# A change to a kernel

A Trainium2 kernel in raw Bass. Each change is traced through the code before it is run; then its result is given, and at the end why.

## The inputs

The reference program's inputs, by name, type and shape:

~~~text
L0_attn_x: float32 [2, 1024, 512]
L0_attn_Wqkv: float32 [512, 384]
L0_attn_bqkv: float32 [384]
L0_attn_Wo: float32 [128, 512]
L0_attn_bo: float32 [512]
L0_ffn_gate_qweight: int32 [64, 1376]
L0_ffn_gate_scales: float32 [4, 1376]
L0_ffn_gate_qzeros: int32 [4, 172]
L0_ffn_gate_g_idx: int32 [512]
L0_ffn_up_qweight: int32 [64, 1376]
L0_ffn_up_scales: float32 [4, 1376]
L0_ffn_up_qzeros: int32 [4, 172]
L0_ffn_up_g_idx: int32 [512]
L0_ffn_down_qweight: int32 [172, 512]
L0_ffn_down_scales: float32 [10, 512]
L0_ffn_down_qzeros: int32 [10, 64]
L0_ffn_down_g_idx: int32 [1376]
~~~

## The kernel

This version passes the check below. Parts that the changes do not touch are left out, as marked.

~~~python
from contextlib import ExitStack
import numpy as np
import concourse.bass as bass
from concourse import mybir
F32 = mybir.dt.float32
F32R = mybir.dt.float32r
BF16 = mybir.dt.bfloat16
I32 = mybir.dt.int32
ALU = mybir.AluOpType
ACT = mybir.ActivationFunctionType
AX_X = mybir.AxisListType.X
P = 128
TOKENS, HID, INTER = 2048, 512, 1376
# ... lines 14 to 16 left out
KT = HID // P
NT = -(-INTER // P)
GK, GD = HID // GROUP, INTER // GROUP
HEAD = HID // 4
# ... lines 21 to 29 left out
UNITS = 3 * NT
QSLOTS = 6
# ... lines 32 to 45 left out
def width(i):
    return min(P, INTER - i * P)
def macaron(nc, x, w_qkv, b_qkv, w_o, b_o, packed, scales, zeros, g_idx, ident, shifts, groups, out):
    ctx = ExitStack()
    with ctx:
# ... lines 51 to 53 left out
        def place(name, shape, dtype, offset=None):
            t = nc.alloc_sbuf_tensor_at(name, shape, dtype, offset=at[0] if offset is None else offset)
            if offset is None:
                at[0] += -(-size_of(shape, dtype) // 32) * 32
            return t
        def placer(first, end):
            here = [first]
            def over(name, shape, dtype):
                t = place(name, shape, dtype, here[0])
# ... lines 63 to 66 left out
        wd = place("wd", [P, NT, 2, HID], F32R)
        blk_at = at[0]
        blk = place("blk", [P, 7, 2, 2, ROWS], F32R)
        ring_at = at[0]
        ring = place("ring", [P, 2, 7, 2, 2, P], F32R)
        h2_at = at[0]
        h2_back = place("h2", [P, NT, ROWS], F32)
        hT_at = at[0]
        hT = place("hT", [P, 3, 2, ROWS], F32R)
        tmp_at = at[0]
        p1s = place("p1s", [P, 2, ROWS], F32)
        u2 = place("u2", [P, 2, ROWS], F32)
        g1 = place("g1", [P, 2, ROWS], F32)
        u3 = place("u3", [P, 2, ROWS], F32)
        tmp_end = at[0]
        xn_at = at[0]
        xn = place("xn", [P, 2, RT, HID], F32)
        xres_at = at[0]
        xres = place("xres", [P, RT, HID], F32)
        scratch_end = at[0]
        idt = place("idt", [P, P], F32)
        shift = place("shift", [P, 1], I32)
        grp = place("grp", [P, 4], F32)
        bqkv = place("bqkv", [P, 3], F32)
        stats = place("stats", [P, 2, RT, 6], F32)
        mv = place("mv", [P, 2, RT, 2], F32)
        rstd = place("rstd", [P, 2, RT], F32)
        nmr = place("nmr", [P, 2, RT], F32)
        mhalf = place("mhalf", [P, RT], F32)
        spare = place("spare", [P, 1], F32)
        mx = place("mx", [P, QT], F32)
        nmx = place("nmx", [P, QT], F32)
        sums = place("sums", [P, QT], F32)
        rinv = place("rinv", [P, QT], F32)
        t24_at = at[0]
        t24 = place("t24", [P, 2, 2, P], F32)
        t13_at = at[0]
        tab_d = place("tab_d", [P, HID], BF16)
        oh_d = place("oh_d", [P, D_COLS], BF16)
        assert at[0] <= nc.sbuf_usable_end, at[0]
        blk_f = place("blk_f", [P, 7, 2, 2, ROWS], F32, blk_at)
        wp = place("wp", [P, NT - 1, 4, 2, 2, P], F32R, blk_at)
        wp_last = place("wp_last", [P, 4, 2, 2, INTER - (NT - 1) * P], F32R, blk_at + (NT - 1) * 8 * HID * 2)
        assert blk_at + (NT - 1) * 8 * HID * 2 + 16 * (INTER - (NT - 1) * P) * 4 <= h2_at + ROWS * 4
        over_h2 = placer(h2_at + ROWS * 4, hT_at)
        xn0 = over_h2("xn0", [P, 2, RT, HID], F32)
# ... lines 113 to 118 stand in the diff
        over_xres = placer(xres_at, scratch_end)
        wf = over_xres("wf", [P, 2, HID], F32)
        hs = over_xres("hs", [P, 2, ROWS], F32)
        wi = place("wi", [P, HID], BF16, t24_at)
        t13 = place("t13", [P, 2, 2, P], F32, t13_at)
        over_wp = placer(blk_at + 7 * 8 * HID * 2, h2_at)
        idx = over_wp("idx", [P, HID + D_COLS], I32)
        idf = over_wp("idf", [P, HID + D_COLS], F32)
        def scratch(name, shape, dtype):
            return over_wp(name, shape, dtype)
        SC = GK * INTER // P
        ZP = 16
        ZC = GK * INTER // PACK // ZP
        SP_D, SC_D = 8 * GD, HID // 8
        ZP_D, ZC_D = 4 * GD, HID // PACK // 4
        cuts = []
        for kind, n_p, n_c, z_p, z_c in (("gu", P, 2 * SC, 2 * ZP, ZC), ("d", SP_D, SC_D, ZP_D, ZC_D)):
            cuts.append((
                scratch(f"sc_{kind}", [P, n_c], F32)[0:n_p, :],
                scratch(f"rest_{kind}", [P, n_c], F32)[0:n_p, :],
                scratch(f"rest2_{kind}", [P, n_c], F32)[0:n_p, :],
                scratch(f"parts_{kind}", [P, 3, n_c], BF16)[0:n_p, :, :],
                scratch(f"zq_{kind}", [P, z_c], I32)[0:z_p, :],
                scratch(f"zi_{kind}", [P, z_c, PACK], I32)[0:z_p, :, :],
                scratch(f"zb_{kind}", [P, z_c, PACK], BF16)[0:z_p, :, :]))
# ... lines 144 to 148 left out
        bo = place("bo", [P, HID], F32, blk_at + (S4 * 4 + 1) * ROWS * 4)
# ... lines 150 to 153 left out
        wo = over_ring("wo", [P, 2, HID], F32R)
# ... lines 155 to 158 left out
        osb = over_tmp("osb", [P, 2, HID], F32)
        oT = over_tmp("oT", [P, 2, 2, 2 * P], F32R)
        over_ring = placer(ring_at, h2_at)
        wq_raw = over_ring("wq_raw", [P, KT, 3 * HEAD], F32)
        wo_raw = over_ring("wo_raw", [P, HID], F32)
        ps = ctx.enter_context(nc.psum_tensor("ps", [P, 8, 512], F32))
        LOW = (0, 4, 4, 0)
        Z_BANK, S_BANK = 2, 3
        def product_bank(q, which):
            return LOW[q] + which
        def plain_bank(half, i, m):
            return 2 * (i % 2) + m if half else 4 + m if i == 0 else m
        def down_bank(q, half, r):
            if q == 0 and half:
                return (3, 2, 0, 1)[r]
            return 4 - LOW[q] + r if half == 0 else LOW[q] + (r - 1) % 4
        def turn_at(q, what, kt):
            if q == 2:
                return {A11: (2, 3), A12: (0, 1), A21: (5, 6), A22: (7, 5)}[what][kt]
            return LOW[q] + (A11, A21, A22, A12).index(what)
        TURN_BANK = (2, 3, 0, 1)
        PT_BANK, PV_BANK, OUT_BANK = 2, 0, 1
# ... lines 181 to 186 stand in the diff
        d_small, d_grp, d_cut_gu, d_cut_d, d_idx_gu, d_idx_d, d_bqkv, d_wq, d_wo, d_bo = (
# ... lines 188 to 193 stand in the diff
        d_row = [None] + [sem(f"d_row{t}") for t in range(1, 12)]
        d_res = [sem(f"d_res{n}") for n in range(RT)]
        d_st = [sem(f"d_st{n}") for n in range(RT)]
        s_gate, s_up, s_sz, s_P1, s_P2, s_P6, s_P7, s_P4, s_P3, s_rows, s_down, s_turn = (
            sem(n) for n in ("s_gate", "s_up", "s_sz", "s_P1", "s_P2", "s_P6", "s_P7", "s_P4", "s_P3", "s_rows", "s_down", "s_turn"))
        s_qkv, s_vturn, s_score, s_pturn, s_pv, s_proj = (
            sem(n) for n in ("s_qkv", "s_vturn", "s_score", "s_pturn", "s_pv", "s_proj"))
        s_silu, s_rhi, s_whi, s_th13, s_th24, s_p1, s_g1, s_g2, s_hhi, s_x21, s_xhi, s_shi = (
            sem(n) for n in ("s_silu", "s_rhi", "s_whi", "s_th13", "s_th24", "s_p1", "s_g1", "s_g2", "s_hhi", "s_x21", "s_xhi", "s_shi"))
        s_ahi, s_qhi, s_qkvhi, s_exp, s_phi, s_ohi, s_out = (
            sem(n) for n in ("s_ahi", "s_qhi", "s_qkvhi", "s_exp", "s_phi", "s_ohi", "s_out"))
        s_unp, s_int, s_wf, s_tab, s_oh, s_h, s_rlo, s_t13, s_tlo13 = (
            sem(n) for n in ("s_unp", "s_int", "s_wf", "s_tab", "s_oh", "s_h", "s_rlo", "s_t13", "s_tlo13"))
        s_u2, s_u3, s_c22, s_c21, s_u1, s_h1, s_hlo, s_sum, s_bn, s_var, s_nmr, s_half, s_xsum, s_xlo, s_slo34 = (
            sem(n) for n in ("s_u2", "s_u3", "s_c22", "s_c21", "s_u1", "s_h1", "s_hlo", "s_sum", "s_bn", "s_var", "s_nmr", "s_half",
                             "s_xsum", "s_xlo", "s_slo34"))
        s_alo, s_qkvlo, s_max, s_nmx, s_plo, s_olo, s_rinv, s_last = (
            sem(n) for n in ("s_alo", "s_qkvlo", "s_max", "s_nmx", "s_plo", "s_olo", "s_rinv", "s_last"))
        s_cst, s_cut, s_ohd, s_rstd, s_wlo, s_t24, s_tlo24, s_h2, s_slo12, s_qlo, s_xb, s_att = (
            sem(n) for n in ("s_cst", "s_cut", "s_ohd", "s_rstd", "s_wlo", "s_t24", "s_tlo24", "s_h2", "s_slo12", "s_qlo", "s_xb", "s_att"))
        s_ln = [sem(f"s_ln{t}") for t in range(12)]
        def f32(ap):
            return ap.bitcast(F32)
# ... lines 217 to 230 left out
        def summed_lo(q, what, kt):
            mine = [s for s in (LOW_TILES if q % 2 else LOW_HALVES) if (s[0] in (S1, S2)) == (what in (S1, S2))]
            return 4 * (q - 1) + mine.index((what, kt)) + 1
        PLAIN_USES = tuple((half, i) for half in range(2) for i in range(NT))
        USES = tuple((0, i) for i in range(NT - 1)) + ((1, 0), (1, 1), (0, NT - 1)) + tuple((1, i) for i in range(2, NT))
        def use(q, half, i):
            return len(USES) * q + (USES if q else PLAIN_USES).index((half, i))
        def unit(u):
            return u % 3, u // 3
        def unit_view(u, flat):
            m, i = unit(u)
            if m == 2:
                return flat[0:width(i), :]
            return flat.rearrange("p (b k c) -> p b k c", b=2, k=2)[:, :, :, 0:width(i)]
        def plain(i):
            return wp_last[:, :, :, :, :] if i == NT - 1 else wp[:, i, :, :, :, :]
        def unit_weights(u, half):
            m, i = unit(u)
            return wd[0:width(i), i, half, :] if m == 2 else plain(i)[:, 2 * m:2 * m + 2, half, :, :]
        q_count = [0] * QSLOTS
        q_ready = []
        for n in range(UNITS):
# ... lines 253 to 258 stand in the diff
            return t[:, :, :, 0:width(i)]
        def ordinal(q, i):
            return NT * (q - 1) + i
        def slot_of(n):
            return (n + 1) % 2
        B_KEPT, ALL_KEPT = 32, 48
        def row_tiles(dram, first):
            return dram[first:first + ROWS, :].rearrange("(r p) c -> p r c", p=P)
        def flat(ap, n_cols):
            return ap.rearrange("g n -> (g n)").rearrange("(p c) -> p c", c=n_cols)
        def spread(indices):
            return indices.rearrange("(o n) -> o n", o=1).to_broadcast([FOLD, indices.shape[0]])
        def table(eng, m, at_row=0):
            if m == 2:
                (_, _, _, parts, _, _, zb), dst, g, done = cuts[1], tab_d, GD, d_tab[3 if at_row else 2]
            else:
                (_, _, _, parts, _, _, zb), dst, g, done, at_row = cuts[0], tab_gu, GK, d_tab[m], FOLD * m
                parts, zb = parts[:, :, m * SC:(m + 1) * SC], zb[m * ZP:(m + 1) * ZP, :, :]
            for j in range(3):
                eng.dma_start(dst[at_row + j * g:at_row + (j + 1) * g, :], parts[:, j, :]).then_inc(done, 16)
            row = at_row + Z_ROW
            eng.dma_start(dst[row:row + g, :], zb.rearrange("p c j -> p (c j)")).then_inc(done, 16)
        def maker(eng, semaphore):
# ... lines 282 to 295 left out
        def unpack_zeros(eng, step, sc, rest, rest2, parts, zq, zi, zb):
            step(*(lambda j=j: eng.tensor_scalar(zi[:, :, j], zq, BITS * j, 15, ALU.logical_shift_right, ALU.bitwise_and)
                   for j in range(PACK)))
            step(lambda: eng.tensor_scalar(zb.rearrange("p c j -> p (c j)"), zi.rearrange("p c j -> p (c j)"),
                                           1.0, None, ALU.add))
# ... lines 301 to 304 left out
        def one_hot(eng, step, cols, which, dst):
            step(lambda: eng.scalar_tensor_tensor(out=dst, in0=idf[:, cols], scalar=grp[:, which:which + 1], in1=dst,
                                                  op0=ALU.is_equal, op1=ALU.add))
        GU_COLS, DOWN_COLS = slice(0, HID), slice(HID, HID + D_COLS)
# ... lines 309 to 314 left out
        def _(sp):
# ... lines 316 to 329 left out
            def load_units(units):
                for u in units:
                    if u >= UNITS:
                        return
                    m, i = unit(u)
                    s = u % QSLOTS
                    if u >= QSLOTS:
                        sp.wait_ge(s_int, u - QSLOTS + 1)
                    for k in range(1 if m == 2 else KT):
                        if m == 2:
                            rows = packed[2][i * 16:i * 16 + width(i) // PACK, :]
                            dst = qs[:, s, :, :].rearrange("p k c -> p (k c)")[0:width(i), :]
                        else:
                            rows = packed[m][k * 16:(k + 1) * 16, i * P:i * P + width(i)]
                            dst = qs[:, s, k, 0:width(i)]
                        n_rows, n_cols = rows.shape
                        src = rows.rearrange("r (o c) -> r o c", o=1).to_broadcast([n_rows, PACK, n_cols])
                        sp.dma_start(dst, src).then_inc(d_q[s], 16)
            def kept(i, parts):
                side = wsaved[i].rearrange("p a (h c) -> p a h c", c=P)[:, parts, :, 0:width(i)]
                return side.rearrange("p a h c -> p (a h c)") if width(i) == P else side.rearrange("p a h c -> p (a h) c")
            def as_kept(i, chip):
                chip = f32(chip)
                return chip.rearrange("p a h k c -> p (a h k c)" if width(i) == P else "p a h k c -> p (a h k) c")
            def save_plain(i):
# ... lines 355 to 360 stand in the diff
                sp.wait_ge(s_tlo24, j + 1)
                sp.dma_start(kept(i, slice(P5, P3)), as_kept(i, t_blocks(i))).then_inc(d_kept[i], 16)
            def load_block(n):
                i = n % NT
                if n < NT:
                    sp.wait_ge(d_kept[i], ALL_KEPT)
                for part, parts in enumerate((slice(0, 4), slice(4, 7))):
                    if n == NT + 2 and part == 0:
                        sp.wait_ge(s_P7, n - 1)
                    elif n >= 2 and n not in (NT, NT + 1):
                        sp.wait_ge((s_P2, s_P3)[part], n - 1)
                    chip = ring[:, slot_of(n), parts, :, :, 0:width(i)]
                    sp.dma_start(as_kept(i, chip), kept(i, parts)).then_inc(d_ring[slot_of(n)][part], 16)
            (sc_gu, _, _, _, zq_gu, _, _), _ = cuts
            for m in range(2):
                sp.dma_start(sc_gu[:, m * SC:(m + 1) * SC], flat(scales[m], SC)).then_inc(d_cut_gu, 16)
            for m in range(2):
                sp.dma_start(zq_gu[m * ZP:(m + 1) * ZP, :], flat(zeros[m], ZC)).then_inc(d_cut_gu, 16)
            sp.dma_start(grp[:, :], groups).then_inc(d_grp, 16)
            sp.dma_start(idt[:, :], ident).then_inc(d_small, 16)
            sp.dma_start(shift[:, :], shifts).then_inc(d_small, 16)
            load_units([0])
            sp.wait_ge(s_cut, CUT_STEPS)
            sp.wait_ge(s_tab, ZERO_STEPS)
            table(sp, 1)
            load_units([1, 2])
            sp.wait_ge(s_cut, 2 * CUT_STEPS)
            sp.wait_ge(s_tab, 2 * ZERO_STEPS)
# ... lines 389 to 411 stand in the diff
                sp.wait_ge(d_kept[i], ALL_KEPT)
            load_block(0)
            load_block(1)
            store_rows(1, stream, ROWS)
            def finish_pair(q, src, dst):
                k = 2 * q + (4 if q >= 2 else 0)
                first = (q % 2) * SEQ
                store_rows(2 * q, dst, first)
                load_residual(k + 1, src, first + ROWS)
                store_rows(2 * q + 1, dst, first + ROWS)
            load_residual(2, x, SEQ)
            for n in range(NT - 2):
                if n == 0:
                    sp.wait_ge(s_turn, turned(1, A12, 1))
                    stored(0)
                    load_rows(4, stream, 0)
                    stored(1)
                    load_rows(5, stream, ROWS)
                load_block(n + 2)
            sp.wait_ge(s_P3, NT - 1)
            sp.dma_start(wq_raw[:, :, :], w_qkv.rearrange("(k p) c -> p k c", p=P)).then_inc(d_wq, 16)
            sp.dma_start(wo_raw[:, :], w_o).then_inc(d_wo, 16)
            sp.wait_ge(s_P3, NT)
            sp.dma_start(bo[:, :], b_o.rearrange("(o n) -> o n", o=1).to_broadcast([P, HID])).then_inc(d_bo, 16)
# ... lines 436 to 491 left out
        def _(pe):
            def product(q, which, bank, slot, i, onto=False):
                w = width(i)
# ... lines 495 to 516 left out
            def down(q, half, i):
                e = use(q, half, i)
                w = width(i)
# ... lines 520 to 527 left out
                mm.then_inc(s_down, 1)
# ... lines 529 to 537 left out
            def plain_product(half, i, m, kts=range(KT), by_tile=False):
                w, x_of = width(i), (xT0, xT1)[half]
                for k in kts:
                    if by_tile:
                        pe.wait_ge(s_rlo, k + 1)
                    mm = passes(ps[0:w, plain_bank(half, i, m), :], lambda h: plain(i)[:, 2 * m + k // 2, h, k % 2, :],
# ... lines 544 to 546 left out
            def scales_zeros(u):
                if u >= UNITS:
                    return
                m, i = unit(u)
                w = width(i)
                if u:
# ... lines 553 to 556 left out
                    pe.wait_ge(s_wf, u)
# ... lines 558 to 568 left out
            def plain_top():
# ... lines 570 to 598 left out
                pe.wait_ge(s_wf, UNITS)
# ... lines 600 to 603 left out
                pe.wait_ge(s_wlo, UNITS)
# ... lines 605 to 871 left out
            pair(2, 1)
            bottom(2)
            pair(3)
            bottom(3)
        @block.scalar
        def _(act):
            def copy(dst, src):
                return act.activation(dst, src, ACT.Copy)
            def ln_apply(t, tiles=range(RT)):
                act.wait_ge(s_nmr, {0: 1, 2: 2, 3: 3}[t])
                for r in tiles:
                    act.activation(x_rows(t)[:, r, :], x_rows(t)[:, r, :], ACT.Identity, bias=nmr[:, t % 2, r:r + 1],
                                   scale=rstd[:, t % 2, r:r + 1]).then_inc(s_ln[t], 1)
            def rows_hi(t):
                for k in range(KT):
                    act.wait_ge(s_turn, KT * t + k + 1)
                    bank = TURN_BANK[k] if t else 4 + k
                    copy((xT0, xT1)[t][:, 0, k, :], ps[:, bank, :]).then_inc(s_rhi, 1)
            def w_hi(u):
                if u >= UNITS:
                    return
                act.wait_ge(s_wf, u + 1)
# ... lines 894 to 905 stand in the diff
                act.wait_ge(s_h, e + 1)
                if e >= 3:
                    act.wait_ge(s_down, e - 2)
                copy(hT[0:w, e % 3, 0, :], hidden(i)[0:w, :] if half else hs[0:w, i % 2, :]).then_inc(s_hhi, 1)
            def plain_top():
                w_hi(1)
                for i in range(NT):
                    w = width(i)
                    act.wait_ge(s_gate, i + 1)
                    if i >= 2:
                        act.wait_ge(s_hlo, i - 1)
                    act.activation(hs[0:w, i % 2, :], ps[0:w, plain_bank(0, i, 0), :], ACT.Silu).then_inc(s_silu, 1)
                    for u in (2, 3) if i == 0 else (3 * i + 3,):
                        w_hi(u)
                    plain_hi(0, i)
                    w_hi(3 * i + 4)
                    w_hi(3 * i + 5)
            def plain_bottom():
                for i in range(NT):
                    w = width(i)
                    if i == NT - 1:
                        act.wait_ge(s_up, 2 * NT)
                    act.wait_ge(s_gate, NT + i + 1)
                    if i == NT - 4:
                        act.wait_ge(d_kept[NT - 1], ALL_KEPT)
                    act.activation(hidden(i)[0:w, :], ps[0:w, plain_bank(1, i, 0), :], ACT.Silu).then_inc(s_silu, 1)
                    if i:
# ... lines 933 to 940 stand in the diff
                copy(blk_f[:, S3, 1, kt, :], ps[:, turn_at(q, A21, kt), :]).then_inc(s_x21, 1)
            def x_hi(q, what, kt):
                act.wait_ge(s_turn, turned(q, what, kt))
                copy(blk[:, what, 0, kt, :], ps[:, turn_at(q, what, kt), :]).then_inc(s_xhi, 1)
            def sum_hi(q, what, kt):
                act.wait_ge(s_xsum, summed(q, what, kt))
                if q == 2 and what == S4 and kt == 1:
                    act.wait_ge(s_xb, 2 * QT)
                copy(blk[:, what, 0, kt, :], blk_f[:, what, 1, kt, :]).then_inc(s_shi, 1)
            def first_out(n):
                act.wait_ge(s_P1, n + 1)
                if n >= 2:
                    act.wait_ge(s_c21, n - 1)
                w = width(n % NT)
                copy(p1s[0:w, n % 2, :], ps[0:w, product_bank(n // NT + 1, 0), :]).then_inc(s_p1, 1)
            def silu_top(n):
                act.wait_ge(s_P2, n + 1)
                if n >= 2:
                    act.wait_ge(s_h1, n - 1)
                if n == NT:
                    act.wait_ge(s_att, 2 * QT - 2)
                w = width(n % NT)
                act.activation(g1[0:w, n % 2, :], ps[0:w, product_bank(n // NT + 1, 0), :], ACT.Silu).then_inc(s_g1, 1)
            def silu_bottom(n):
                i = n % NT
                act.wait_ge(s_c21, n + 1)
                act.activation(hidden(i)[0:width(i), :], hidden(i)[0:width(i), :], ACT.Silu).then_inc(s_g2, 1)
            def top_hi(q, i):
                e, n, w = use(q, 0, i), ordinal(q, i), width(i)
                act.wait_ge(s_h1, n + 1)
                if e >= 3:
                    act.wait_ge(s_down, e - 2)
                copy(hT[0:w, e % 3, 0, :], u2[0:w, n % 2, :]).then_inc(s_hhi, 1)
            def bottom_hi(q, i):
                if q == 0:
                    plain_hi(1, i)
                    return
                e, w = use(q, 1, i), width(i)
                act.wait_ge(s_h2, ordinal(q, i) + 1)
                act.wait_ge(s_down, e - 2)
# ... lines 981 to 1142 left out
        def _(dve):
            def minus(dst, a, b):
                return dve.tensor_tensor(out=dst, in0=a, in1=b, op=ALU.subtract)
            def plus(dst, a, b):
                return dve.tensor_tensor(out=dst, in0=a, in1=b, op=ALU.add)
# ... lines 1148 to 1154 left out
            def ln_var(t):
# ... lines 1156 to 1161 left out
                dve.tensor_scalar(rstd[:, t % 2, :], mv[:, t % 2, :, 1], EPS, None, ALU.add).then_inc(s_var, 1)
# ... lines 1163 to 1171 left out
            def x_sum(q, what, kt):
# ... lines 1173 to 1177 left out
                if what == S1:
                    dve.wait_ge(s_x21, copied(q, kt))
                    plus(dst, turned_tile(A22), a21).then_inc(s_xsum, 1)
                elif what == S3:
                    dve.wait_ge(s_xsum, summed(q, S1, kt))
                    minus(dst, turned_tile(A11), a21).then_inc(s_xsum, 1)
                elif what == S2:
                    dve.wait_ge(s_xsum, summed(q, S1, kt))
                    minus(dst, blk_f[:, S1, 1, kt, :], turned_tile(A11)).then_inc(s_xsum, 1)
                else:
                    dve.wait_ge(s_xsum, summed(q, S2, kt))
                    minus(dst, turned_tile(A12), blk_f[:, S2, 1, kt, :]).then_inc(s_xsum, 1)
            def x_sum_split(what, kt):
# ... lines 1191 to 1195 left out
                if what == S2:
                    dve.wait_ge(s_xsum, summed(2, S1, kt))
                    minus(dst, blk_f[:, S1, 1, kt, :], high).then_inc(s_half, 1)
                    dve.wait_ge(s_half, half)
                    minus(dst, dst, low).then_inc(s_xsum, 1)
                elif what == S4:
                    dve.wait_ge(s_xsum, summed(2, S2, kt))
                    minus(dst, high, blk_f[:, S2, 1, kt, :]).then_inc(s_half, 1)
                    dve.wait_ge(s_half, half)
                    plus(dst, dst, low).then_inc(s_xsum, 1)
                else:
                    dve.wait_ge(s_xsum, summed(2, S1, kt))
                    minus(dst, high, dst).then_inc(s_half, 1)
                    dve.wait_ge(s_half, half)
                    plus(dst, dst, low).then_inc(s_xsum, 1)
            def x_lo(q, what, kt):
                dve.wait_ge(s_xhi, split(q, what, kt))
                minus(blk[:, what, 1, kt, :], ps[:, turn_at(q, what, kt), :], f32(blk[:, what, 0, kt, :])).then_inc(s_xlo, 1)
            def sum_lo(q, what, kt):
                dve.wait_ge(s_shi, summed(q, what, kt))
                minus(blk[:, what, 1, kt, :], blk_f[:, what, 1, kt, :], f32(blk[:, what, 0, kt, :])).then_inc(s_slo34, 1)
            def rows_lo(t):
                dst = (xT0, xT1)[t]
                for k in range(KT):
                    bank = TURN_BANK[k] if t else 4 + k
                    dve.wait_ge(s_rhi, KT * t + k + 1)
                    minus(dst[:, 1, k, :], ps[:, bank, :], f32(dst[:, 0, k, :])).then_inc(s_rlo, 1)
            def unpack(u):
                if u >= UNITS:
                    return
                s = u % QSLOTS
                dve.wait_ge(d_q[s], q_ready[u])
                flat = unit_view(u, qs[:, s, :, :].rearrange("p k c -> p (k c)"))
                dve.tensor_scalar(flat, flat, shift[0:flat.shape[0], 0:1], 15, ALU.logical_shift_right,
                                  ALU.bitwise_and).then_inc(s_unp, 1)
            def dequantise(u, unpack_next=True):
                if u >= UNITS:
                    return
                flat = unit_view(u, qs[:, u % QSLOTS, :, :].rearrange("p k c -> p (k c)"))
                dve.wait_ge(s_unp, u + 1)
                dve.wait_ge(s_sz, u + 1)
                minus(unit_view(u, wi[:, :]), flat, unit_view(u, ps[:, Z_BANK, :])).then_inc(s_int, 1)
# ... lines 1238 to 1243 stand in the diff
                    unpack(u + 1)
            def plain_lo(half, i):
                e, w = use(0, half, i), width(i)
                dve.wait_ge(s_hhi, e + 1)
                minus(hT[0:w, e % 3, 1, :], hidden(i)[0:w, :] if half else hs[0:w, i % 2, :], f32(hT[0:w, e % 3, 0, :]))\
                    .then_inc(s_hlo, 1)
            def plain_top():
                dequantise(1)
                dve.wait_ge(s_ohd, 2)
                one_hot(dve, hots, DOWN_COLS, 1, oh_d[:, :])
                for i in range(NT):
                    w = width(i)
                    for u in (2, 3, 4) if i == 0 else (3 * i + 3,):
                        dequantise(u)
                    dve.wait_ge(s_up, i + 1)
                    dve.wait_ge(s_silu, i + 1)
                    dve.tensor_tensor(out=hs[0:w, i % 2, :], in0=hs[0:w, i % 2, :], in1=ps[0:w, plain_bank(0, i, 1), :],
                                      op=ALU.mult).then_inc(s_h, 1)
                    if i:
                        dequantise(3 * i + 4)
                    if i == 2:
                        ln_stats(1)
                    if i == 4:
                        ln_var(1)
                    if i == 6:
                        ln_apply(1)
# ... lines 1270 to 1285 stand in the diff
                dve.wait_ge(s_th13, j + 1)
                minus(t_blocks(i)[:, 0:4:2, 1, :, :], t, f32(t_blocks(i))[:, 0:4:2, 0, :, :]).then_inc(s_tlo13, 1)
            def plain_bottom():
                for i in range(NT):
                    w = width(i)
                    dve.wait_ge(s_up, NT + i + 1)
                    dve.wait_ge(s_silu, NT + i + 1)
                    dve.tensor_tensor(out=hidden(i)[0:w, :], in0=hidden(i)[0:w, :], in1=ps[0:w, plain_bank(1, i, 1), :],
                                      op=ALU.mult).then_inc(s_h, 1)
                    if i:
                        first_blocks_lo(i - 1)
                    first_blocks(i)
                    if i in (1, 2, 4, 5):
                        ln_stats(2 if i < 3 else 3, (0, 1) if i in (1, 4) else (2, 3))
                    if i in (2, 5):
# ... lines 1301 to 1308 stand in the diff
                dve.wait_ge(s_p1, n + 1)
                dve.wait_ge(s_P6, n + 1)
                plus(u2[0:w, n % 2, :], ps[0:w, product_bank(n // NT + 1, 1), :], p1s[0:w, n % 2, :]).then_inc(s_u2, 1)
            def up_bottom(n):
                w, q = width(n % NT), n // NT + 1
                if n >= 2:
                    dve.wait_ge(s_h2, n - 1)
                dve.wait_ge(s_P7, n + 1)
                plus(u3[0:w, n % 2, :], ps[0:w, product_bank(q, 1), :], p1s[0:w, n % 2, :]).then_inc(s_u3, 1)
                dve.wait_ge(s_u3, n + 1)
                plus(u3[0:w, n % 2, :], ps[0:w, product_bank(q, 2), :], u3[0:w, n % 2, :]).then_inc(s_c22, 1)
            def gate_bottom(n):
                i = n % NT
                w = width(i)
                dve.wait_ge(s_P4, n + 1)
                plus(hidden(i)[0:w, :], ps[0:w, product_bank(n // NT + 1, 1), :], p1s[0:w, n % 2, :]).then_inc(s_c21, 1)
            def up_top(n):
                w = width(n % NT)
                dve.wait_ge(s_P3, n + 1)
                plus(u2[0:w, n % 2, :], ps[0:w, product_bank(n // NT + 1, 2), :], u2[0:w, n % 2, :]).then_inc(s_u1, 1)
                dve.wait_ge(s_u1, n + 1)
                dve.wait_ge(s_g1, n + 1)
                dve.tensor_tensor(out=u2[0:w, n % 2, :], in0=u2[0:w, n % 2, :], in1=g1[0:w, n % 2, :], op=ALU.mult)\
                    .then_inc(s_h1, 1)
            def top_lo(q, i):
                e, n, w = use(q, 0, i), ordinal(q, i), width(i)
                dve.wait_ge(s_hhi, e + 1)
                minus(hT[0:w, e % 3, 1, :], u2[0:w, n % 2, :], f32(hT[0:w, e % 3, 0, :])).then_inc(s_hlo, 1)
            def bottom_lo(q, i):
                if q == 0:
                    plain_lo(1, i)
                    return
                e, w = use(q, 1, i), width(i)
                dve.wait_ge(s_hhi, e + 1)
                minus(hT[0:w, e % 3, 1, :], hidden(i)[0:w, :], f32(hT[0:w, e % 3, 0, :])).then_inc(s_hlo, 1)
            def residual(q, half):
                g = 2 * q + half
                k = g + (4 if q >= 2 else 0)
                for r in range(RT):
                    if r < RT - 1:
                        dve.wait_ge(s_rows, (RT - 1) * g + r + 1)
                    else:
                        dve.wait_ge(s_down, use(q, half, NT - 1) + 1)
                    dve.wait_ge(d_res[r], 16 * (k + 1))
                    dve.scalar_tensor_tensor(out=xres[:, r, :], in0=ps[:, down_bank(q, half, r), :], scalar=0.5, in1=xres[:, r, :],
                                             op0=ALU.mult, op1=ALU.add).then_inc(s_sum, 1)
# ... lines 1355 to 1395 left out
            def t_lo(a, kts):
                dst = x_turned(a)
                for k in kts:
                    dve.wait_ge(s_ahi, KT * a + k + 1)
                    minus(dst[:, 1, k, :], ps[:, TURN_BANK[k], :], f32(dst[:, 0, k, :])).then_inc(s_alo, 1)
# ... lines 1401 to 1433 left out
            def p_lo(b, j):
                m, g = QT * b + j, j // 2
                for half in range(2):
                    dve.wait_ge(s_phi, 2 * m + half + 1)
                    at_ = (slice(4 * half, 4 * half + 4), slice((j % 2) * P, (j % 2 + 1) * P))
                    minus(pT[:, g % 2, 1, at_[0], at_[1]], ps[:, PT_BANK + half, :].rearrange("p (k c) -> p k c", k=4),
# ... lines 1440 to 1443 left out
            def total(b, j):
# ... lines 1445 to 1448 left out
                dve.scalar_tensor_tensor(out=xres[:, j % RT, :], in0=ps[:, out_bank(b, j), :], scalar=rinv[:, j:j + 1],
                                         in1=xres[:, j % RT, :], op0=ALU.mult, op1=ALU.add).then_inc(s_last, 1)
            def qk_lo(a, j, dst):
# ... lines 1452 to 1454 left out
                dve.scalar_tensor_tensor(out=dst[:, 1, cols], in0=ps[:, (Q_BANK, K_BANK)[j][half], :], scalar=bqkv[:, j:j + 1],
                                         in1=f32(dst[:, 0, cols]), op0=ALU.add, op1=ALU.subtract).then_inc(s_qkvlo, 1)
            def v_lo(a):
# ... lines 1458 to 1460 left out
                minus(v[:, 1, rows_, :].rearrange("p c d -> p (c d)"), ps[:, VT_BANK[half], :],
                      f32(v[:, 0, rows_, :]).rearrange("p c d -> p (c d)")).then_inc(s_qkvlo, 1)
            def heads_out(b, g):
                dve.wait_ge(s_ohi, 4 * b + g + 1)
                minus(oT[:, g % 2, 1, :], ps[:, PV_BANK, 0:2 * P], f32(oT[:, g % 2, 0, :])).then_inc(s_olo, 1)
# ... lines 1466 to 1525 left out
                    sum_lo(2, what, kt)
            up_bottom(NT)
            gate_bottom(NT)
            up_top(NT)
            top_lo(2, 0)
            pair(2, 1)
            bottom(2)
            pair(3)
            bottom(3)
        @block.gpsimd
        def _(pool):
            def minus(dst, a, b):
                return pool.tensor_tensor(out=dst, in0=a, in1=b, op=ALU.subtract)
            def deviation(t):
                pool.wait_ge(s_var, 2 * (t + 1))
                pool.tensor_tensor(out=rstd[:, t % 2, :], in0=rstd[:, t % 2, :], in1=mhalf[:, :], op=ALU.pow).then_inc(s_rstd, 1)
            def ln_apply(t, tiles=range(RT)):
                pool.wait_ge(s_rstd, t + 1)
                for r in tiles:
                    pool.tensor_scalar(x_rows(t)[:, r, :], x_rows(t)[:, r, :], mv[:, t % 2, r, 0:1], rstd[:, t % 2, r:r + 1],
                                       ALU.subtract, ALU.mult).then_inc(s_ln[t], 1)
            def w_lo(u):
                pool.wait_ge(s_whi, u + 1)
# ... lines 1549 to 1565 stand in the diff
                pool.wait_ge(s_shi, summed(q, what, kt))
                pool.wait_ge(s_xsum, summed(q, S2 if what == S1 else S4, kt))
                minus(blk[:, what, 1, kt, :], blk_f[:, what, 1, kt, :], f32(blk[:, what, 0, kt, :])).then_inc(s_slo12, 1)
            def hidden_bottom(n):
                i = n % NT
                w = width(i)
                pool.wait_ge(s_g2, n + 1)
                pool.wait_ge(s_c22, n + 1)
                pool.tensor_tensor(out=hidden(i)[0:w, :], in0=hidden(i)[0:w, :], in1=u3[0:w, n % 2, :], op=ALU.mult).then_inc(s_h2, 1)
            def pair(q):
                t = {1: 4, 2: 10}.get(q)
                for i in range(NT):
                    if t and i in (4, 7):
                        deviation(t + (i == 7))
                        ln_apply(t + (i == 7))
                    hidden_bottom(ordinal(q, i))
            def bottom(q):
                for kt in range(2):
                    for what in (S1, S2):
                        sum_lo(q + 1, what, kt)
            _, (sc_d, _, _, _, zq_d, _, _) = cuts
            pool.dma_start(sc_d, flat(scales[2], SC_D)).then_inc(d_cut_d, 16)
# ... lines 1588 to 1603 left out
            for u in range(UNITS):
# ... lines 1605 to 1613 left out
            for k in range(KT):
                pool.wait_ge(s_qhi, k + 1)
                minus(wq[:, 1, k, :], wq_raw[:, k, :], f32(wq[:, 0, k, :])).then_inc(s_qlo, 1)
            pool.wait_ge(s_qhi, KT + 1)
            minus(wo[:, 1, :], wo_raw[:, :], f32(wo[:, 0, :])).then_inc(s_qlo, 1)
            pool.wait_ge(d_bo, 16)
            def add_bias(b, tiles):
                for j in tiles:
                    r = j % RT
                    pool.wait_ge(d_res[r], 16 * (5 + 2 * b + j // RT))
                    pool.tensor_tensor(out=xres[:, r, :], in0=xres[:, r, :], in1=bo[:, :], op=ALU.add).then_inc(s_xb, 1)
            def total(b, j):
                pool.wait_ge(s_out, QT * b + j + 1)
                pool.tensor_tensor(out=xres[:, j % RT, :], in0=xres[:, j % RT, :], in1=osb[:, j % 2, :], op=ALU.add)\
# ... lines 1628 to 1649 left out
def kernel(**inputs):
# ... lines 1651 to 1654 left out
    def take(name, a):
        a = np.ascontiguousarray(a)
        arrays[name] = a
        return nc.dram_tensor(name, a.shape, mybir.dt.from_np(a.dtype), kind="ExternalInput").ap()
# ... lines 1659 to 1664 left out
    out = nc.dram_tensor("out_0", (TOKENS, HID), F32, kind="ExternalOutput").ap()
# ... lines 1666 to 1672 left out
~~~

## The check

Each version is built for the chip and then run in the instruction-level simulator with its race detector on. The run must end, and the outputs must be finite and agree with the reference within bounds. A version can fail by a data race, a semaphore race, a deadlock, NaN or inf, wrong values, a read of memory that it has not written, or a refusal by the build. The simulator fills memory that was never written with NaN and refuses most reads of bytes that still belong to an earlier tile.

## Change 1, to the kernel above

~~~diff
--- before.py
+++ after.py
@@ -113,6 +113,7 @@
         tab_gu = over_h2("tab_gu", [P, INTER], BF16)
         oh_gu = over_h2("oh_gu", [P, HID], BF16)
         t_last = place("t_last", [P, 4, 2, 2, INTER - (NT - 1) * P], F32R, h2_at + ROWS * 4)
+        full = place("full", [P, 2, 4, 2, P], F32, hT_at)
         xT0 = place("xT0", [P, 2, KT, ROWS], F32R, xn_at)
         xT1 = place("xT1", [P, 2, KT, ROWS], F32R, tmp_at)
         qs = place("qs", [P, QSLOTS, KT, P], I32, tmp_at)
@@ -181,6 +182,7 @@
         Q_BANK, K_BANK, V_BANK, VT_BANK = (5, 1), (6, 4), (4, 0), (7, 0)
         QKV_ORDER = ((2, 0, 1), (1, 2, 0))
         wsaved = nc.dram_tensor("wsaved", [NT, P, 7, 4 * P], F32, kind="Internal").ap()
+        wfull = nc.dram_tensor("wfull", [NT, P, 2, HID], F32, kind="Internal").ap()
         stream = nc.dram_tensor("stream", [2 * TOKENS, HID], F32, kind="Internal").ap()
         def sem(name):
             return ctx.enter_context(nc.semaphore(name))
@@ -188,6 +190,8 @@
             sem(n) for n in ("d_small", "d_grp", "d_cut_gu", "d_cut_d", "d_idx_gu", "d_idx_d", "d_bqkv", "d_wq", "d_wo", "d_bo"))
         d_q = [sem(f"d_q{n}") for n in range(QSLOTS)]
         d_tab = [sem(f"d_tab{n}") for n in range(4)]
+        d_full = [sem(f"d_full{n}") for n in range(2)]
+        d_back = [sem(f"d_back{n}") for n in range(2)]
         d_kept = [sem(f"d_kept{n}") for n in range(NT)]
         d_ring = [[sem(f"d_ring{n}{part}") for part in range(2)] for n in range(2)]
         d_x0 = [sem(f"d_x0{n}") for n in range(RT)]
@@ -253,6 +257,12 @@
             q_count[n % QSLOTS] += 16 * (1 if n % 3 == 2 else KT)
             q_ready.append(q_count[n % QSLOTS])
         T_ORDER = (NT - 1,) + tuple(range(NT - 1))
+        def full_slot(j):
+            return 1 - j % 2
+        def full_blocks(j):
+            return full[:, full_slot(j), :, :, 0:width(T_ORDER[j])]
+        def full_saves(u):
+            return 16 * len([v for v in range(u % 2, u, 2) if v % 3 < 2])
         def t_blocks(i):
             return t_last[:, :, :, :, :] if i == NT - 1 else plain(i)
         def fp32_t(t, i):
@@ -355,6 +365,22 @@
                 sp.wait_ge(s_wlo, 3 * i + 2)
                 sp.dma_start(kept(i, slice(P1, P2 + 1)), as_kept(i, plain(i)[:, 0:2, :, :, :])).then_inc(d_kept[i], 16)
                 sp.dma_start(kept(i, slice(P3, P3 + 1)), as_kept(i, plain(i)[:, 3:4, :, :, :])).then_inc(d_kept[i], 16)
+            def save_full(u):
+                m, i = unit(u)
+                if m < 2:
+                    sp.wait_ge(s_wf, u + 1)
+                    sp.dma_start(unit_view(u, wfull[i, :, m, :]), unit_view(u, wf[:, u % 2, :])).then_inc(d_full[u % 2], 16)
+            def load_full(j):
+                i = T_ORDER[j]
+                if j < 2:
+                    sp.wait_ge(s_down, NT if full_slot(j) else NT - 1)
+                else:
+                    sp.wait_ge(s_t13, j - 1)
+                    sp.wait_ge(s_t24, 2 * (j - 1))
+                for n in range(2):
+                    sp.wait_ge(d_full[n], full_saves(UNITS + 1 - n))
+                sp.dma_start(full_blocks(j).rearrange("p b k c -> p (b k) c"),
+                             wfull[i].rearrange("p m (b c) -> p (m b) c", c=P)[:, :, 0:width(i)]).then_inc(d_back[full_slot(j)], 16)
             def save_t(j):
                 i = T_ORDER[j]
                 sp.wait_ge(s_tlo13, j + 1)
@@ -389,23 +415,29 @@
             table(sp, 2)
             load_units([3, 4, 5])
             load_rows(1, x, ROWS)
-            load_units([6, 7])
             table(sp, 2, FOLD)
             sp.dma_start(bqkv[:, :], b_qkv.rearrange("(j p) -> p j", p=P), allow_slow_non_contiguous=True).then_inc(d_bqkv, 16)
-            load_units([8, 9])
-            for i in range(NT):
-                save_plain(i)
-                load_units((3 * i + 10, 3 * i + 11, 3 * i + 12))
+            for u in range(UNITS):
+                save_full(u)
+                load_units([u + QSLOTS])
+                if u >= 4 and u % 3 == 1:
+                    save_plain(u // 3 - 1)
+            save_plain(NT - 1)
             sp.wait_ge(s_up, NT)
             load_rows(2, x, 2 * ROWS)
             sp.wait_ge(s_wlo, UNITS)
             sp.wait_ge(s_hlo, NT)
             load_residual(0, x, 0)
+            load_full(0)
+            load_full(1)
             load_rows(3, x, 3 * ROWS)
+            load_full(2)
             save_t(0)
             store_rows(0, stream, 0)
             load_residual(1, x, ROWS)
             for j in range(1, NT):
+                if j + 2 < NT:
+                    load_full(j + 2)
                 save_t(j)
             sp.wait_ge(s_up, 2 * NT)
             for i in (NT - 4, NT - 3, NT - 2, NT - 1):
@@ -894,12 +926,12 @@
                 copy(unit_weights(u, 0), unit_view(u, wf[:, u % 2, :])).then_inc(s_whi, 1)
             def t_blocks_hi(j):
                 i = T_ORDER[j]
-                act.wait_ge(s_t13, 3 * j + 3)
+                act.wait_ge(s_t13, j + 1)
                 if i < NT - 1:
                     act.wait_ge(s_up, NT + i + 1)
                     act.wait_ge(d_kept[i], B_KEPT)
                 copy(t_blocks(i)[:, 0:4:2, 0, :, :], fp32_t(t13, i)).then_inc(s_th13, 1)
-                act.wait_ge(s_t24, 4 * j + 4)
+                act.wait_ge(s_t24, 2 * j + 2)
                 copy(t_blocks(i)[:, 1:4:2, 0, :, :], fp32_t(t24, i)).then_inc(s_th24, 1)
             def plain_hi(half, i):
                 e, w = use(0, half, i), width(i)
@@ -933,8 +965,11 @@
                         t_blocks_hi(i - 1)
                     if i in (5, 6, 8, 9):
                         ln_apply(2 if i < 7 else 3, (0, 1) if i in (5, 8) else (2, 3))
-                    if i in (3, 4):
-                        plain_hi(1, i - 3)
+                    if i == 3:
+                        plain_hi(1, 0)
+                act.wait_ge(s_t13, NT - 1)
+                act.wait_ge(s_t24, 2 * (NT - 1))
+                plain_hi(1, 1)
                 t_blocks_hi(NT - 1)
             def x21(q, kt):
                 act.wait_ge(s_turn, turned(q, A21, kt))
@@ -1238,6 +1273,8 @@
                 dve.wait_ge(s_int, u + 1)
                 if u >= 2:
                     dve.wait_ge(s_wlo, u - 1)
+                    if (u - 2) % 3 < 2:
+                        dve.wait_ge(d_full[u % 2], full_saves(u))
                 dve.tensor_tensor(out=unit_view(u, wf[:, u % 2, :]), in0=unit_view(u, wi[:, :]),
                                   in1=unit_view(u, ps[:, S_BANK, :]), op=ALU.mult).then_inc(s_wf, 1)
                 if unpack_next:
@@ -1270,16 +1307,12 @@
                     plain_lo(0, i)
                     dequantise(3 * i + 5)
             def first_blocks(j):
-                i = T_ORDER[j]
-                t, b = fp32_t(t13, i), f32(plain(i))
+                b = full_blocks(j)
                 if j:
-                    dve.wait_ge(s_t24, 4 * j - 3)
+                    dve.wait_ge(s_t24, 2 * j - 1)
                     dve.wait_ge(s_tlo13, j)
-                minus(t, b[:, 2:4, 0, :, :], b[:, 0:4:2, 0, :, :]).then_inc(s_t13, 1)
-                dve.wait_ge(s_t13, 3 * j + 1)
-                plus(t, t, b[:, 2:4, 1, :, :]).then_inc(s_t13, 1)
-                dve.wait_ge(s_t13, 3 * j + 2)
-                minus(t, t, b[:, 0:4:2, 1, :, :]).then_inc(s_t13, 1)
+                dve.wait_ge(d_back[full_slot(j)], 16 * (j // 2 + 1))
+                minus(fp32_t(t13, T_ORDER[j]), b[:, 2:4, :, :], b[:, 0:4:2, :, :]).then_inc(s_t13, 1)
             def first_blocks_lo(j):
                 i = T_ORDER[j]
                 t = fp32_t(t13, i)
@@ -1301,8 +1334,9 @@
                         ln_var(2 if i < 3 else 3)
                     if i in (4, 7):
                         ln_shift(2 if i < 5 else 3)
-                    if i in (4, 5):
-                        plain_lo(1, i - 4)
+                    if i == 4:
+                        plain_lo(1, 0)
+                plain_lo(1, 1)
                 first_blocks_lo(NT - 1)
             def middle(n):
                 w = width(n % NT)
@@ -1549,17 +1583,13 @@
                 minus(unit_weights(u, 1), unit_view(u, wf[:, u % 2, :]), f32(unit_weights(u, 0))).then_inc(s_wlo, 1)
             def second_blocks(j):
                 i = T_ORDER[j]
-                t1, t, b = fp32_t(t13, i), fp32_t(t24, i), f32(plain(i))
+                t1, t, b = fp32_t(t13, i), fp32_t(t24, i), full_blocks(j)
                 if j:
                     pool.wait_ge(s_tlo24, j)
-                pool.wait_ge(s_t13, 3 * j + 3)
-                minus(t[:, 0, :, :], b[:, 3, 0, :, :], t1[:, 0, :, :]).then_inc(s_t24, 1)
-                pool.wait_ge(s_t24, 4 * j + 1)
-                pool.tensor_tensor(out=t[:, 0, :, :], in0=t[:, 0, :, :], in1=b[:, 3, 1, :, :], op=ALU.add).then_inc(s_t24, 1)
-                pool.wait_ge(s_t24, 4 * j + 2)
-                minus(t[:, 1, :, :], b[:, 1, 0, :, :], t[:, 0, :, :]).then_inc(s_t24, 1)
-                pool.wait_ge(s_t24, 4 * j + 3)
-                pool.tensor_tensor(out=t[:, 1, :, :], in0=t[:, 1, :, :], in1=b[:, 1, 1, :, :], op=ALU.add).then_inc(s_t24, 1)
+                pool.wait_ge(s_t13, j + 1)
+                minus(t[:, 0, :, :], b[:, 3, :, :], t1[:, 0, :, :]).then_inc(s_t24, 1)
+                pool.wait_ge(s_t24, 2 * j + 1)
+                minus(t[:, 1, :, :], b[:, 1, :, :], t[:, 0, :, :]).then_inc(s_t24, 1)
                 pool.wait_ge(s_th24, j + 1)
                 minus(t_blocks(i)[:, 1:4:2, 1, :, :], t, f32(t_blocks(i))[:, 1:4:2, 0, :, :]).then_inc(s_tlo24, 1)
             def sum_lo(q, what, kt):
~~~

### Trace

1. Hunks in order.
- `full`: 2·4·2·128·4 = 8192 B per partition, placed at `hT_at`.
- New DRAM tensor `wfull` [11, P, 2, 512].
- New semaphores `d_full[2]`, `d_back[2]`.
- Helpers `full_slot`, `full_blocks`, `full_saves`.
- SP functions `save_full` (reads `wf`, writes `wfull`) and `load_full` (reads `wfull`, writes `full`).
- SP schedule: unit loads, saves and three early `load_full` calls are interleaved differently.
- ACT: `t_blocks_hi` thresholds become j+1 and 2j+2; `plain_hi(1, 1)` moves after the loop behind two waits.
- DVE: `dequantise` waits on `d_full`; `first_blocks` is one subtraction from `full`; `plain_lo(1, 1)` moves.
- Pool: `second_blocks` has two subtractions from `full`.

2. Overlay on `hT`. `hT` is three slots of 2·512·4 = 4096 B, so `full` slot 0 is `hT` slot 0, `full` slot 1 is `hT` slot 1, and `hT` slot 2 is free of it. Top uses are e = 0..10. Slot 1 is last used by e = 10 and slot 0 by e = 9. `load_full(0)` takes slot 1 and waits `s_down` >= 11; `load_full(1)` takes slot 0 and waits >= 10. SP has also waited `s_hlo` >= NT. Those lines close the entry.

3. Exit from the overlay. `plain_hi(1, 0)` has e = 11, slot 2, so i == 3 is harmless. `plain_hi(1, 1)` has e = 12, slot 0. The last user of `full` slot 0 is j = 9. The waits `s_t13` >= 10 and `s_t24` >= 20 cover both readers of j = 9. e = 13 takes slot 1, last held by j = 10; ACT has by then passed `t_blocks_hi(10)`, which waits 11 and 22. Closed.

4. Layout. A gate or up unit is viewed as (b, k, c) with b = k = 2, stored at `wfull[i, :, m, :]`. The load merges (m b) into 8 rows of 128 columns, so row 4m + 2b + k arrives at `full[2m + b, k]`, the order of `plain(i)[:, 2 * m:2 * m + 2, half, k]`. For i = 10 both sides use 96 columns, so no unwritten columns are read. The save at width 96 has b and k mergeable, leaving partition, row, column. `minus` of blocks 2:4 and 0:4:2 gives [P, 2, 2, w], matching `t13`; the two Pool results equal the old hi+lo formulas up to rounding.

5. Counts of the T chain. `s_t13` rises by 1 per j, `s_t24` by 2. `first_blocks(j)` waits 2j-1, the first Pool increment of j-1, the only Pool reader of `t13`. `second_blocks` waits 2j+1 before using `t[:, 0]`. `load_full(j)` waits j-1 and 2(j-1), hence both readers of j-2. First: j = 2 waits 1 and 2; middle: j = 6 waits 5 and 10; last: j = 10 waits 9 and 18. `d_back` for j = 10 must reach 96, and slot 1 has six loads (0, 2, 4, 6, 8, 10). Each load follows the consumption of its predecessor on that semaphore, so increments do not mix.

6. Counts of `d_full`. Even saves are 17 units less 6 with v % 3 == 2, giving 11; odd saves are 16 less 5, giving 11. Both totals in `load_full` are 176. Can two saves share a semaphore in flight? The write of unit u+2 waits for u's save whenever u % 3 < 2, and the next same-parity save waits `s_wf` beyond that. No.

7. SP loop and deadlock. At u, `load_units([u + 6])` waits `s_int` >= u+1, already implied by `s_wf` for gate and up units. `save_plain(u // 3 - 1)` waits `s_wlo` >= u-2; at u = 4 that is 2, at u = 16 it is 14, at u = 31 it is 29. `dequantise(u)` needs the save of u-2, which needs `s_wf` >= u-1, already given. No cycle appears there. `load_full(0)` needs `s_down` = 11, whose printed inputs are top-half only; the PE issue lines are left out. `load_full(2)` needs j = 0, which of the `load_full` calls needs only `load_full(0)`; `save_t(0)` follows. No cycle is visible.

8. Removed reads of `plain(i)`. ACT still waits `s_up` >= NT+i+1 and `d_kept[i]` >= 32 before overwriting it, and the saves behind `d_kept` follow `s_wlo`. DVE and Pool write the low parts only after `s_th13` or `s_th24`. `t_last` starts at `h2_at + ROWS * 4`, where `wp_last` has ended, so writing it overwrites no `plain(i)`. Closed.

9. The new DMA reads `wf`; who guards its end of life? `over_xres = placer(xres_at, scratch_end)` puts `wf` at the start of `xres`. One slot is 512·4 = 2048 B, so `wf[:, 0, :]` is `xres[:, 0, :]` and `wf[:, 1, :]` is `xres[:, 1, :]`. During the unit loop the DVE wait protects reuse. The last saves are u = 30 (slot 0) and u = 31 (slot 1, 31 % 3 = 1). `dequantise(32)` waits `full_saves(32)` on `d_full[0]`, which includes 30, so slot 0 is covered. Slot 1 would be covered by unit 33, which does not exist.

10. Does another line cover save 31? SP issues it, then `save_plain(NT - 1)`, waits `s_up` NT, calls `load_rows(2, ...)`, waits `s_wlo` >= UNITS and `s_hlo` >= NT, then calls `load_residual(0, x, 0)`. `s_wlo` = 33 proves Pool finished reading `wf`, and `s_hlo` = 11 that DVE finished reading `hs`; neither is raised by, or after a wait on, save 31. The wait `d_full[1]` >= 176 stands in `load_full(0)`, one statement after `load_residual(0)`. The body of `load_residual` is left out, but the diff does not touch it, so it cannot name the new `d_full`.

11. Does the shared SP queue order the pair? The Trainium skill's page "DMA: Bandwidth & Descriptors" says that nothing orders DMAs across the 16 engines and that the completion semaphore is the ordering a kernel author has. Its same-engine guarantee about finished reads does not extend to other engines. So the read of `wf` slot 1 by save 31 and the residual's write of `xres[:, 1, :]` have no proven order. The long time between them makes wrong bytes unlikely, but is not an ordering.

12. Semaphore total: the printed names plus four stay under the 256 on the core, of which some are reserved. The placed `full` adds no space, as it lies inside `hT`.

13. Weighing. Counts, layouts and the `hT` overlay close. The open fault is the last odd save's read of `wf` against the first residual load, missing its wait on every schedule. The forecast is a data race on SBUF. The remaining doubt is whether the detector treats two DMAs of one queue as ordered for a read followed by a write.

Verdict before the run: it fails with a data race (chance of passing: 30 in 100).

### Result

The version passed the check. It also gave the right result on a Trainium2 chip.

## Why change 1 passed

A near version deadlocked:

~~~text
DeadlockException: Deadlock detected!
simulate(): machine quiescent with 64 timeline(s) still parked — deadlock:
  core 0 I-182: parked on SemWait { wait: SyncWait { sync_type: semaphore, id: 200, ant_name: Some("s_int"), wait_mode: sem_ge_imm, wait_value: Some(4), wait_reg: None }, receive_overhead_ns: 0 }
  core 0 I-5551: parked on SemWait { wait: SyncWait { sync_type: semaphore, id: 201, ant_name: Some("s_wf"), wait_mode: sem_ge_imm, wait_value: Some(3), wait_reg: None }, receive_overhead_ns: 8 }
[cut]
~~~

From that version to this one:

~~~diff
--- before.py
+++ after.py
@@ -366,7 +366,7 @@
                 sp.dma_start(kept(i, slice(P1, P2 + 1)), as_kept(i, plain(i)[:, 0:2, :, :, :])).then_inc(d_kept[i], 16)
                 sp.dma_start(kept(i, slice(P3, P3 + 1)), as_kept(i, plain(i)[:, 3:4, :, :, :])).then_inc(d_kept[i], 16)
-            def save_full(i):
-                for m in range(2):
-                    u = 3 * i + m
+            def save_full(u):
+                m, i = unit(u)
+                if m < 2:
                     sp.wait_ge(s_wf, u + 1)
                     sp.dma_start(unit_view(u, wfull[i, :, m, :]), unit_view(u, wf[:, u % 2, :])).then_inc(d_full[u % 2], 16)
@@ -416,12 +416,12 @@
             load_units([3, 4, 5])
             load_rows(1, x, ROWS)
-            load_units([6, 7])
             table(sp, 2, FOLD)
             sp.dma_start(bqkv[:, :], b_qkv.rearrange("(j p) -> p j", p=P), allow_slow_non_contiguous=True).then_inc(d_bqkv, 16)
-            load_units([8, 9])
-            for i in range(NT):
-                save_full(i)
-                save_plain(i)
-                load_units((3 * i + 10, 3 * i + 11, 3 * i + 12))
+            for u in range(UNITS):
+                save_full(u)
+                load_units([u + QSLOTS])
+                if u >= 4 and u % 3 == 1:
+                    save_plain(u // 3 - 1)
+            save_plain(NT - 1)
             sp.wait_ge(s_up, NT)
             load_rows(2, x, 2 * ROWS)
~~~

The easiest place to break is SP's order between freeing and filling. `dequantise(2)` raises `s_int` to 3, then needs `d_full[0]` at `full_saves(2)` = 16, which only the save of unit 0 gives.

In the near version SP first ran `load_units([8, 9])`. Unit 9 waits `s_int` >= 9 - 6 + 1 = 4, the value on which I-182 is parked. The fourth increment belongs to `dequantise(3)`, behind `dequantise(2)` on DVE, and the save was still behind the load on SP. `s_wf` therefore stayed at 2. I-5551, parked at 3, waits for unit 2's `wf`; the message does not name its engine.

Here `save_full(u)` stands before `load_units([u + QSLOTS])`. The load at u waits `s_int` >= u+1, and `dequantise(u)` needs at most the save of u-2, already issued. Unit 9 is loaded at u = 3, after saves 0, 1 and 3. Saving per unit also matters: by count, the old loop's load of unit 12 wanted `s_int` >= 7, while `dequantise(5)` needed save 3, issued only in the next trip (not run).

The deciding rule comes from the code's counts and the message: an in-order issuer must not wait on progress that needs its own later DMA.

The trace in hindsight. Step 11 turned an unproved order into the forecast. It said the guarantee about finished reads "does not extend to other engines", without checking whether other engines matter. Save 31 has 128 partitions on its SBUF side, and `xres[:, 1, :]` has the same 128. The DMA page gives such a transfer a fixed partition-to-engine map, and on one engine's queue a later descriptor's completion means the earlier one has finished reading. If `load_residual`, whose body is left out, issues matching 128-partition loads from SP, the read and write of each partition likely share an engine, which favours read-then-write order.

The passing version has the same pair and no printed `d_full` wait between them; the run reported no race. Whether the detector uses that rule or an omitted wait is not shown, and neither pass proves the order.

Step 7 was sound and closed the real deadlock risk, though it omitted `save_plain(NT - 1)`, which waits `s_wlo` >= 32. The recounts in steps 5 and 6 hold.

To carry over. When a DMA save is added that frees a buffer for DVE, check that its issuer does not first wait on a later DVE count. For a DMA read followed by a DMA write of the same partitions from one queue, compare the engine maps before calling it a race, and do not take a pass as proof of order.
